# A change to a kernel

A Trainium2 kernel in raw Bass. Each change is traced through the code before it is run; then its result is given, and at the end why.

## The inputs

The reference program's inputs, by name, type and shape:

~~~text
x: float32 [32, 64, 1024]
itok_B_0_15: int32 [32]
condB_coeff: float32 [32]
mask_Bx4096x4096_ik1: int32 [32, 1024, 1024]
L0_cond_weights: float32 [16, 64, 64]
L0_cond2_W: float32 [1024, 1024]
L0_cond2_b: float32 [1024]
L0_ffn_w_int: int8 [1024, 1024]
L0_ffn_w_scale: float32 []
L0_ffn_bias: float32 [1024]
~~~

## The kernel

This version passes the check below. Parts that the changes do not touch are left out, as marked.

~~~python
from contextlib import ExitStack
import numpy as np
import concourse.bass as bass
from concourse import mybir
F32 = mybir.dt.float32
F32R = mybir.dt.float32r
BF16 = mybir.dt.bfloat16
I32 = mybir.dt.int32
I8 = mybir.dt.int8
U32 = mybir.dt.uint32
ALU = mybir.AluOpType
ACT = mybir.ActivationFunctionType
AX = mybir.AxisListType
P = 128
B, C, L = 32, 64, 1024
PAIRS = B * C // P
LAST = PAIRS - 1
HALF = L // 2
KC = L // P
QT = L // 4
TAU = QT + 2
TOPK = 6
NCOND = 16
# ... lines 24 to 34 stand in the diff
          (4, 0), (4, 1), (5, 0), (6, 0), (7, 0), (5, 1), (6, 1), (7, 1))
LOW_DONE = HALVES.index((7, 0))
# ... lines 37 to 42 stand in the diff
    w = 2 * np.pi / L
# ... lines 44 to 51 stand in the diff
def by_dve(t):
    return (t - LEAD) % STEPS in (DVE_STEPS if t >= STEPS + LEAD else DVE_FIRST)
def dve_signs(t):
# ... lines 55 to 57 left out
def linear_halves(p, s):
    if p == LAST - 1 and s >= 5:
# ... lines 60 to 63 left out
        return [(p - 1, h) for h in ((11,), (12,), (13,), (14, 15))[s]]
    return []
LAST_HALVES = {1: (0,), 2: (1,), 3: (2, 3), 4: (4,), 5: (5, 6), 6: (7,), 7: (8, 9), 8: (10,), 9: (11, 12), 10: (13,),
# ... lines 67 to 77 stand in the diff
            place[name] = -(-nc.sbuf_base // 32) * 32
            return ctx.enter_context(nc.sbuf_tensor(name, shape, dt))
        def over(earlier, name, shape, dt, skip=0):
            return nc.alloc_sbuf_tensor_at(name, shape, dt, offset=place[earlier] + skip)
        def ps(name, shape):
            return ctx.enter_context(nc.psum_tensor(name, shape, F32))
        def sem(name):
            return ctx.enter_context(nc.semaphore(name))
        w_hi, w_lo = sb("w_hi", [P, KC, L], F32R), sb("w_lo", [P, KC, L], F32R)
        w_raw = over("w_lo", "w_raw", [P, KC, L], F32)
        h2t = sb("h2t", [P, PAIRS, KC, P], F32)
        ring = sb("ring", [P, R, L], F32R)
# ... lines 90 to 105 stand in the diff
        power_t = sb("power_t", [P, 2, P], BF16)
        other, gap = sb("other", [P, 1], F32), sb("gap", [P, 1], F32)
        clear = sb("clear", [P, 1], BF16)
        flag = sb("flag", [1, 1], I32)
        top = sb("top", [P, 8], F32)
        neg_top = sb("neg_top", [P, 1], F32)
        expo = sb("expo", [P, 8], F32)
        exp_sum = sb("exp_sum", [P, 1], F32)
        prob = sb("prob", [P, 8], F32)
        lag = sb("lag", [P, 8], U32)
        part_sum = sb("part_sum", [P, 2], F32)
        bit_u = over("odd", "bit_u", [P, 10, 8], U32)
        bit, bit_not = (over("odd", name, [P, 10, 8], F32, at) for name, at in (("bit", 320), ("bit_not", 640)))
# ... lines 119 to 143 stand in the diff
        prod = [dif[0], dif[1], lin, ab]
        def quarters(bank):
            return ab[:, bank, :].rearrange("p (k r) -> p k r", k=4)
        def w_bf(k):
            return w_bf_a[:, k, :] if k < KC // 2 else w_bf_b[:, k - KC // 2, :]
# ... lines 149 to 178 stand in the diff
        xt_lo_sb, dve_sign, s_sb, h2_sb, ht_sb, amax_sb, w_lo_sb = map(
            sem, ["xt_lo_sb", "dve_sign", "s_sb", "h2_sb", "ht_sb", "amax_sb", "w_lo_sb"])
        rows_sb, before_last_sb, last_dif1_sb, wq_dve, amax_row_sb, sc_sb, scales = map(
# ... lines 182 to 188 stand in the diff
            def load_mask(u):
                wait(sp, sign_used, 2 * u + 2 - R)
                i = 2 * u % R
                sp.dma_start(ring_i[:, i:i + 2, :], mask_units[u]).then_inc(mask_in[u % (R // 2)], 16)
            def load_cond(pair, b):
                v = sp.value_load(tok[0:1, 2 * pair + b:2 * pair + b + 1], min_val=0, max_val=NCOND - 1)
                if b == 0:
                    wait(sp, y_mm, pair - 1)
                sp.dma_start(cond[pair % 2][rows_of(b), rows_of(b)], cond_w[v]).then_inc(cond_in[pair % 2], 16)
            def load_w(k):
                sp.dma_start(w_raw[:, k, :], w2t[:, k, :]).then_inc(w_in[k], 16)
            sp.dma_start(tok[:], itok.rearrange("(a n) -> a n", a=1)).then_inc(tok_in, 16)
# ... lines 201 to 233 stand in the diff
                        load_cond(m, 1)
# ... lines 235 to 248 stand in the diff
            for i in range(2):
                cols = slice(i * HALF, (i + 1) * HALF)
                sp.wait_ge(last_res, i + 1)
                sp.dma_start(out_rows[LAST][:, cols], x1_of(LAST)[:, cols]).then_inc(stored[3], 16)
            for i in range(4):
                sp.wait_ge(stored[i], 16 * (PAIRS // 4 + (i == 3)))
        @block.tensor
        def _(pe):
            def keep_warm(count, dst, data):
                for _ in range(count):
                    pe.matmul(dst, data[:, 0:P], data, start=True, stop=True)
            def cond_y(m, dst=ab):
                pe.wait_ge(x_in_s[m % 2], 16 * (m // 2 + 1))
                pe.wait_ge(cond_in[m % 2], 32 * (m // 2 + 1))
# ... lines 263 to 265 left out
                for i in range(2):
                    mm = pe.matmul(dst[:, i, :], cond[m % 2][:], x_of(m)[:, i * HALF:(i + 1) * HALF], start=True, stop=True)
                mm.then_inc(y_mm, 1)
            def fold_transposed(n):
                pe.wait_ge(fold_sb, n + 1)
                pe.wait_ge(y_sb, n + 1)
                for c in range(2):
                    mm = pe.matmul(quarters(0)[:, c, :], fold[:, c * P:(c + 1) * P], eye16[:], start=True, stop=True)
                mm.then_inc(dt_mm, 1)
            def spectrum(n):
                pe.wait_ge(dt_sb, n + 1)
                for j in range(2):
                    for c in range(2):
                        mm = pe.matmul(quarters(1)[:, j, :], fwd[:, c, j * P:(j + 1) * P], folded_t[:, c, :],
                                       start=(c == 0), stop=(c == 1))
                mm.then_inc(f_mm, 1)
            def odd_correlation(n):
                pe.wait_ge(sq_sb, n + 1)
                for j in range(2):
                    mm = pe.matmul(ab[:, 0, 0:TAU], power_t[:, j, :], inv[:, j, :], start=(j == 0), stop=(j == 1))
# ... lines 286 to 289 left out
            def transpose_x1(n):
                if n > 0:
                    pe.wait_ge(x1_sb, n + 1)
                if n > 0:
                    wait(pe, ht_sb, 2 * (n - 1))
                for half in range(2):
                    if n == 0:
                        pe.wait_ge(x1_half, half + 1)
                    for c in range(4):
                        k = 4 * half + c
                        mm = pe.transpose(quarters(half)[:, c, :], x_of(n)[:, 2 * P * (k // 2) + k % 2:2 * P * (k // 2 + 1):2], eye[:])
                    mm.then_inc(xt_mm, 1)
            def transpose_h2(o, half, bank):
                pe.wait_ge(h2_sb, 2 * o + 2)
                for c in range(4):
                    k = 4 * half + c
                    mm = pe.transpose(quarters(bank)[:, c, :], h2t[:, o, k, :], eye[:])
                mm.then_inc(ht_mm, 1)
            def difference(p, s):
                t = STEPS * p + s
                par, c = s // KC, s % KC
                if s == 0 or p == 0 and s == KC // 2:
                    halves = 2 if p > 0 or s > 0 else 1
                    pe.wait_ge(xt_hi_sb, 2 * p + halves)
# ... lines 314 to 319 stand in the diff
                    pe.wait_ge(act_sign, act_signs(t))
                lhs = xs[p % 2][:, c, 2 * par:2 * par + 2, :].rearrange("p a r -> p (a r)")
                for i in range(2):
                    mm = pe.matmul(dif[par][:, i, :], lhs, ring[:, t % R, i * HALF:(i + 1) * HALF],
                                   start=(c == 0), stop=(c == KC - 1))
                mm.then_inc(sign_used, 1)
            def linear(p, h):
                k, i = HALVES[h]
                if k == 0:
                    wait(pe, h2_sb, 2 * p - 1 + i)
                if h % 8 == 0:
                    pe.wait_ge(xw_sb, 2 * p + h // 8 + 1)
                if p == 0 and i == 0:
                    pe.wait_ge(w_hi_sb, k + 1)
# ... lines 334 to 337 left out
                cols = slice(i * HALF, (i + 1) * HALF)
                pe.matmul(lin[:, i, :], xw[:, k, :], w_hi[:, k, cols], start=(k == 0), stop=False)
                pe.matmul(lin[:, i, :], xw[:, k, :], w_lo[:, k, cols], start=False, stop=False)
                mm = pe.matmul(lin[:, i, :], lo, w_hi[:, k, cols], start=False, stop=(k == KC - 1))
                if h == 7:
                    mm.then_inc(lin_first, 1)
                if h == LOW_DONE:
                    mm.then_inc(lin_low, 1)
                if h == 15:
                    mm.then_inc(lin_mm, 1)
            def last_linear(h):
                i, k = h // KC, h % KC
                if h == 0 or h == KC // 2:
                    pe.wait_ge(xw_sb, 2 * LAST + h // 4 + 1)
                if h == KC:
                    pe.wait_ge(h2_sb, 2 * LAST)
                dst = (ab[:, 0, :], lin[:, 1, :])[i]
                lo = xs[LAST % 2][:, k, 1:3, :].rearrange("p a r -> p (a r)")
                cols = slice(i * HALF, (i + 1) * HALF)
                pe.matmul(dst, xw[:, k, :], w_hi[:, k, cols], start=(k == 0), stop=False)
                pe.matmul(dst, xw[:, k, :], w_lo[:, k, cols], start=False, stop=False)
                mm = pe.matmul(dst, lo, w_hi[:, k, cols], start=False, stop=(k == KC - 1))
                if k == KC - 1:
                    mm.then_inc(last_lin, 1)
            def linear_at(p, s):
                if p == LAST:
                    for h in LAST_HALVES.get(s, ()):
                        last_linear(h)
# ... lines 366 to 389 stand in the diff
                    difference(p, s)
                    linear_at(p, s)
                    if s == 2 and n < PAIRS:
# ... lines 393 to 410 left out
                    if s == 13 and p == LAST:
                        pe.wait_ge(before_last_sb, 2)
                        pe.wait_ge(ht_sb, 2 * LAST)
                        for half in range(2):
                            for c in range(4):
                                mm = pe.transpose(quarters(half)[:, c, :], h2t[:, LAST, 4 * half + c, :], eye[:])
                            mm.then_inc(ht_mm, 1)
            table = inv[:].rearrange("p a t -> p (a t)")[:, 0:HALF]
            pe.wait_ge(s_sb, B - 1)
            keep_warm(2, dif[0][:, 0, :], table)
            pe.wait_ge(rows_sb, 2)
            for half, there in enumerate([last_dif0_sb, last_dif1_sb]):
                pe.wait_ge(there, 1)
                for k in range(4 * half, 4 * half + 4):
                    mm = pe.matmul(lin[:, half, (k % 4) * C:(k % 4 + 1) * C], last_dif[:, k * P:(k + 1) * P],
                                   both_rows[:], start=True, stop=True)
                mm.then_inc(last_t, 1)
            keep_warm(20, dif[0][:, 0, :], table)
            pe.wait_ge(wq_dve, 3)
            pe.wait_ge(wq_act, 5)
            for pair in range(PAIRS):
                dst, b = prod[pair % 4], pair % 2
                if pair == 0:
                    for k in range(KC):
                        pe.wait_ge(q_sb if k >= KC // 2 else first_q, 1)
                        for i in range(2):
                            mm = pe.matmul(dst[:, i, :], q8[:, b, k, :], w_bf(k)[:, i * HALF:(i + 1) * HALF],
                                           start=(k == 0), stop=(k == KC - 1))
                    mm.then_inc(mm_done, 1)
                    continue
                pe.wait_ge(q_sb, pair + 1)
                wait(pe, acc_sb, pair - 3)
                for i in range(2):
                    for k in range(KC):
                        mm = pe.matmul(dst[:, i, :], q8[:, b, k, :], w_bf(k)[:, i * HALF:(i + 1) * HALF],
                                       start=(k == 0), stop=(k == KC - 1))
                    if pair == LAST:
                        mm.then_inc(last_mm, 1)
                if pair < LAST:
                    mm.then_inc(mm_done, 1)
        @block.scalar
        def _(act):
            def evac_y(m, src=ab):
                act.wait_ge(y_mm, m + 1)
                wait(act, x1_sb, m)
# ... lines 456 to 468 left out
            def xt_high(n):
                wait(act, lin_mm, n - 1)
                for half in range(2):
                    act.wait_ge(xt_mm, 2 * n + half + 1)
# ... lines 473 to 475 left out
            def side_by_side(p, half):
                if half == 0:
                    wait(act, lin_first, p)
                else:
                    wait(act, lin_mm, p)
                ks = slice(4 * half, 4 * half + 4)
                act.wait_ge(xt_hi_sb, 2 * p + half + 1)
                nc.scalar.activation(xw[:, ks, :].rearrange("p k (a r) -> p k a r", a=2), xs[p % 2][:, ks, 0:4:3, :],
                                     ACT.Copy).then_inc(xw_sb, 1)
            def convert(t):
                if t < CHUNKS and not by_dve(t):
                    act.wait_ge(mask_in[t // 2 % (R // 2)], 16 * (t // R + 1))
                    nc.scalar.activation(ring[:, t % R, :], ring_i[:, t % R, :], ACT.Copy, scale=2.0, bias=-1.0)\
                        .then_inc(act_sign, 1)
# ... lines 490 to 515 stand in the diff
            nc.scalar.activation(y[:, 0:HALF], ab[:, 0, :], ACT.Copy).then_inc(y_sb, 1)
            evac_folded(0)
            squares(0)
            convert(0)
            convert(2)
            load_x(2)
# ... lines 522 to 528 stand in the diff
                    if s == 0 and 0 <= o < LAST - 1:
                        scaled_other_part(2 * p - 1)
                    if s == 1 and p < LAST:
# ... lines 532 to 534 left out
                    if s == 4 and p < LAST:
# ... lines 536 to 541 left out
                        xt_high(n)
                    if s == 6 and p > 0 and m < PAIRS:
# ... lines 544 to 553 stand in the diff
                        side_by_side(p, 0)
                        scaled_other_part(2 * p - 1)
                    if s == 2 and p == LAST:
                        side_by_side(p, 1)
# ... lines 558 to 564 stand in the diff
            integer_weights(6)
            integer_weights(7)
            act.wait_ge(scales, 1)
            def round_h2(pair):
                wait(act, q_sb, pair - 1)
                src = h2t[:, pair].rearrange("p k r -> p (k r)")
                parts = [(slice(0, HALF), first_rnd), (slice(HALF, L), rnd_sb)] if pair == 0 else [(slice(0, L), rnd_sb)]
                for cols, done in parts:
                    nc.scalar.activation(rnd[:, pair % 2, cols], src[:, cols], ACT.Identity, bias=magic[:, 0:1],
                                         scale=inv_scale[:, 0:1]).then_inc(done, 1)
            def evac(pair):
                act.wait_ge(mm_done, pair + 1)
                wait(act, scaled_sb, pair - 1)
                nc.scalar.activation(acc[:, pair % 2, :].rearrange("p (n c) -> p n c", n=2), prod[pair % 4][:],
                                     ACT.Copy).then_inc(acc_sb, 1)
# ... lines 580 to 590 left out
        def _(dve):
# ... lines 592 to 612 left out
            def whole_softmax(n):
# ... lines 614 to 664 left out
                with dve.Fori(0, TOPK) as i:
                    src = yq[:]
                    for j in range(10):
                        d, dst = 1 << j, (corr, turned)[j % 2]
                        wait(dve, general, 3 * j)
# ... lines 670 to 672 left out
                        for to, fr in ((slice(0, L - d), slice(d, L)), (slice(L - d, L), slice(0, d))):
                            nc.vector.scalar_tensor_tensor(out=dst[:, to], in0=src[:, fr],
                                                           scalar=bit[:, j, bass.ds(i, 1)], in1=dst[:, to],
                                                           op0=ALU.mult, op1=ALU.add).then_inc(general, 1)
                        src = dst
                    dve.wait_ge(general, 30)
                    nc.vector.scalar_tensor_tensor(out=x_of(n)[:], in0=src, scalar=prob[:, bass.ds(i, 1)],
                                                   in1=x_of(n)[:], op0=ALU.mult, op1=ALU.add).then_inc(general, 1)
                    dve.wait_ge(general, 31)
                    dve.sem_clear(general)
            def make_x1(n):
                dve.wait_ge(flag_mm, n + 1)
                nc.vector.tensor_copy(flag[:], ab[0:1, 0, 0:1]).then_inc(flag_sb, 1)
                dve.wait_ge(flag_sb, n + 1)
                rows = dve.value_load(flag[0:1, 0:1])
                with dve.If(rows < P):
                    whole_softmax(n)
                    if n == 0:
                        dve.nop().then_inc(x1_half, 1)
# ... lines 692 to 700 stand in the diff
                    else:
                        nc.vector.tensor_tensor(x_of(n)[:], x_of(n)[:], y[:], ALU.add).then_inc(general, 1)
# ... lines 703 to 706 left out
            def xt_low(n):
                for half in range(2):
                    dve.wait_ge(xt_hi_sb, 2 * n + half + 1)
                    ks = slice(4 * half, 4 * half + 4)
                    nc.vector.tensor_tensor(xs[n % 2][:, ks, 1:3, :],
                                            quarters(half).rearrange("p k (a r) -> p k a r", a=2),
# ... lines 713 to 719 stand in the diff
                if t < CHUNKS and by_dve(t):
                    dve.wait_ge(mask_in[t // 2 % (R // 2)], 16 * (t // R + 1))
                    nc.vector.tensor_scalar(ring[:, t % R, :], ring_i[:, t % R, :], 2.0, -1.0, ALU.mult, ALU.add)\
                        .then_inc(dve_sign, 1)
            def both_parts(b):
# ... lines 725 to 731 stand in the diff
                dve.wait_ge((lin_low, lin_mm)[i], o + 1)
                cols = slice(i * HALF, (i + 1) * HALF)
                nc.vector.tensor_tensor(h2_of(o)[:, cols], lin[:, i, :], h2_of(o)[:, cols], ALU.add).then_inc(h2_sb, 1)
            def evac_h2(o, half, bank):
                dve.wait_ge(ht_mm, 2 * o + half + 1)
                ks = slice(4 * half, 4 * half + 4)
                nc.vector.tensor_tensor(h2t[:, o, ks, :], quarters(bank),
                                        bias2[:, ks].unsqueeze(2).broadcast_to([P, 4, P]), ALU.add).then_inc(ht_sb, 1)
# ... lines 740 to 746 left out
            def add_last_linear(i):
                dve.wait_ge(last_lin, i + 1)
                dve.wait_ge(s_sb, B - 1)
                dve.wait_ge(zero_rows, 1)
                cols = slice(i * HALF, (i + 1) * HALF)
                part = (ab[:, 0, :], lin[:, 1, :])[i]
                nc.vector.tensor_tensor(h2_of(LAST)[:, cols], part, h2_of(LAST)[:, cols], ALU.add)\
                    .then_inc(before_last_sb, 1)
            def weights_low(k):
                dve.wait_ge(w_hi_sb, k + 1)
                nc.vector.tensor_tensor(w_lo[:, k, :], w_raw[:, k, :], w_hi[:, k, :].bitcast(F32), ALU.subtract)\
                    .then_inc(w_lo_sb, 1)
            def integer_weights(k):
                dve.wait_ge(wq_in[k // (KC // 2)], 16)
                nc.vector.tensor_copy(w_bf(k), w_i8(k)).then_inc(wq_dve, 1)
            nc.vector.memset(warm[:], 1.0).then_inc(warm_sb, 1)
# ... lines 763 to 766 left out
            screen(0)
            make_x1(0)
# ... lines 769 to 779 stand in the diff
                    if p == 0 and s == 13:
                        add_bias(0)
                    if s == 0 and 0 <= o < LAST - 1:
                        both_parts(2 * p - 1)
                    if p > 0 or s + LEAD >= SIGNS_AHEAD:
                        convert(STEPS * p + s + LEAD)
                    if s == 2 and o >= 0:
                        add_linear(o, 0)
                    if s == (4 if p < LAST else 2) and o >= 0:
# ... lines 789 to 796 stand in the diff
                        screen(n)
                    if s == 7 and o >= 0:
# ... lines 799 to 819 left out
            dve.wait_ge(ht_sb, 2 * LAST + 2)
# ... lines 821 to 823 left out
            for half in range(2):
                ks = slice(4 * half, 4 * half + 4)
                dve.wait_ge(last_t, half + 1)
# ... lines 827 to 830 left out
            for half in range(2):
                dve.wait_ge(ht_sb, 2 * LAST + half + 3)
# ... lines 833 to 835 left out
            dve.wait_ge(amax_all_sb, 1)
            nc.vector.tensor_scalar(zero[:], amax_all[:], 0.0, None, ALU.is_equal)
            nc.vector.tensor_scalar(quot[:], amax_all[:], 1.0 / 127.0, None, ALU.mult).then_inc(sc_sb, 1)
            dve.wait_ge(sc_sb, 1)
            nc.vector.scalar_tensor_tensor(out=rest[:], in0=quot[:], scalar=-128.0, in1=amax_all[:],
                                           op0=ALU.mult, op1=ALU.add).then_inc(sc_sb, 1)
            dve.wait_ge(sc_sb, 2)
            nc.vector.tensor_tensor(rest[:], rest[:], quot[:], ALU.add).then_inc(sc_sb, 1)
            dve.wait_ge(sc_sb, 3)
            nc.vector.scalar_tensor_tensor(out=quot[:], in0=rest[:], scalar=1.0 / 127.0, in1=quot[:],
                                           op0=ALU.mult, op1=ALU.add).then_inc(sc_sb, 1)
            dve.wait_ge(sc_sb, 4)
# ... lines 848 to 855 stand in the diff
            def quantize(pair):
                b = pair % 2
                wait(dve, mm_done, pair - 1)
                if pair == 0:
                    for half, (there, low, done) in enumerate([(first_rnd, first_low, first_q), (rnd_sb, low_sb, q_sb)]):
                        part = rnd[:, 0, half * HALF:(half + 1) * HALF]
# ... lines 862 to 872 left out
                nc.vector.tensor_scalar(q8[:, b].rearrange("p k r -> p (k r)"), rnd[:, b, :], MAGIC, None,
                                        ALU.subtract).then_inc(q_sb, 1)
            def finish(pair):
                b = pair % 2
                dve.wait_ge(acc_sb, pair + 1)
                wait(dve, res_sb, pair - 1)
# ... lines 879 to 886 stand in the diff
                if pair >= 2:
                    finish(pair - 2)
            finish(PAIRS - 2)
            dve.wait_ge(res_sb, PAIRS - 2)
            for i in range(2):
                cols = slice(i * HALF, (i + 1) * HALF)
                dve.wait_ge(last_acc, i + 1)
# ... lines 894 to 919 stand in the diff
def kernel(x, itok_B_0_15, condB_coeff, mask_Bx4096x4096_ik1, L0_cond_weights, L0_cond2_W, L0_cond2_b,
           L0_ffn_w_int, L0_ffn_w_scale, L0_ffn_bias):
    import concourse.bacc as bacc
    from concourse.bass_utils import run_bass_kernel_spmd as run
    fwd, inv, eye = screen_tables()
    def rows_to_partitions(a):
# ... lines 926 to 943 stand in the diff
            for k, a in arrays.items()]
    out = nc.dram_tensor("out", (B, C, L), F32, kind="ExternalOutput").ap()
    adaln_attn_ffn(nc, *args, out)
    r = run(nc, [{f"in_{k}": a for k, a in arrays.items()}], core_ids=[0])
    return r.results[0]["out"]
~~~

## The check

Each version is built for the chip and then run in the instruction-level simulator with its race detector on. The run must end, and the outputs must be finite and agree with the reference within bounds. A version can fail by a data race, a semaphore race, a deadlock, NaN or inf, wrong values, a read of memory that it has not written, or a refusal by the build. The simulator fills memory that was never written with NaN and refuses most reads of bytes that still belong to an earlier tile.

## Change 1, to the kernel above

~~~diff
--- before.py
+++ after.py
@@ -24,11 +24,16 @@
 MAGIC = 12582912.0
 STEPS = 2 * KC
 CHUNKS = PAIRS * STEPS
-R = 12
+R = 8
 LEAD = 2
-X1_KEPT = PAIRS - 2
-W1_CHUNK = CHUNKS - 12
-W1_SLOT = W1_CHUNK % R
+ODD_STORED = tuple(range(1, LAST, 2))
+LATE_STORED = (0, 2, 4)
+LATE_BODY = {14: 0, 12: 1, 10: 2}
+ON_CHIP = (6, 8, 10, 12, 14)
+STORED = tuple(sorted(ODD_STORED + LATE_STORED))
+FWD_AT, EYE_AT, B2_AT, INV_AT = 0, QT, QT + P // 2, QT + P // 2 + KC
+TABLE = INV_AT + TAU
+ROW = L + B + 1
 GAP = 104.0
 KEEP = 0.8
 HALVES = ((0, 0), (1, 0), (0, 1), (1, 1), (2, 0), (2, 1), (3, 0), (3, 1),
@@ -37,6 +42,10 @@
 DVE_STEPS = (1, 3, 4, 12, 13, 15)
 DVE_FIRST = (1, 13, 15)
 SIGNS_AHEAD = 4
+def bf16_words(a):
+    bits = np.ascontiguousarray(a, dtype=np.float32).view(np.uint32)
+    half = ((bits + 0x7FFF + ((bits >> 16) & 1)) >> 16).astype(np.uint16)
+    return np.ascontiguousarray(half).view(np.int32)
 def screen_tables():
     t = np.arange(QT) + 0.5
     k = 2 * np.arange(QT) + 1
@@ -44,8 +53,7 @@
     fwd = np.cos(w * np.outer(t, k)).reshape(2, P, QT).transpose(1, 0, 2).reshape(P, 2 * QT)
     inv = np.zeros((P, 2, TAU))
     inv[:, :, :QT + 1] = (2 / L * np.cos(w * np.outer(k, np.arange(QT + 1)))).reshape(2, P, QT + 1).transpose(1, 0, 2)
-    return (np.ascontiguousarray(fwd, dtype=np.float32), inv.reshape(P, 2 * TAU).astype(np.float32),
-            np.eye(P, dtype=np.float32))
+    return bf16_words(fwd), bf16_words(inv.reshape(P, 2 * TAU)), np.eye(P, dtype=np.float32)
 def wait(eng, sem, value):
     if value > 0:
         eng.wait_ge(sem, value)
@@ -67,11 +75,11 @@
                11: (14, 15)}
 def rows_of(b):
     return slice(C * b, C * b + C)
-def adaln_attn_ffn(nc, x_in, itok, coeff, mask, cond_w, w2t, b2, wqt, w_scale, bias, t_fwd, t_inv, t_eye, out):
+def adaln_attn_ffn(nc, x_in, itok, mask, cond_w, w2t, wqt, consts, tables, t_eye, out):
     x_rows = x_in.rearrange("(n a) c t -> n (a c) t", a=2)
     out_rows = out.rearrange("(n a) c t -> n (a c) t", a=2)
     mask_units = mask.rearrange("b (u p k) o -> (b u) p k o", k=2, p=P)
-    x1_dram = nc.dram_tensor("x1_scratch", (X1_KEPT, P, L), F32, kind="Internal").ap()
+    x1_dram = nc.dram_tensor("x1_scratch", (PAIRS, P, L), F32, kind="Internal").ap()
     with ExitStack() as ctx:
         place = {}
         def sb(name, shape, dt):
@@ -90,16 +98,20 @@
         ring_i = over("ring", "ring_i", [P, R, L], I32)
         xs = [sb(f"xs{q}", [P, KC, 4, C], F32R) for q in range(2)]
         xw = sb("xw", [P, KC, P], F32R)
-        x = [sb(f"x{q}", [P, L], F32) for q in range(2)]
+        x_odd = sb("x_odd", [P, L], F32)
+        x_keep = [sb(f"x_keep{i}", [P, L], F32) for i in range(len(ON_CHIP))]
         y = sb("y", [P, L], F32)
         bias_row = sb("bias_row", [P, L], F32)
         eye = sb("eye", [P, P], F32)
         cond = [sb(f"cond{q}", [P, P], F32) for q in range(2)]
-        coef = sb("coef", [P, B], F32)
-        bias2 = sb("bias2", [P, KC], F32)
+        const = sb("const", [P, B + 1], F32)
         tok = sb("tok", [1, B], I32)
-        fwd, inv = sb("fwd", [P, 2, QT], BF16), sb("inv", [P, 2, TAU], BF16)
-        eye16, ones = sb("eye16", [P, P], BF16), sb("ones", [P, 1], BF16)
+        table = sb("table", [P, TABLE], I32)
+        fwd = over("table", "fwd", [P, 2, QT], BF16, 4 * FWD_AT)
+        eye16 = over("table", "eye16", [P, P], BF16, 4 * EYE_AT)
+        bias2 = over("table", "bias2", [P, KC], F32, 4 * B2_AT)
+        inv = over("table", "inv", [P, 2, TAU], BF16, 4 * INV_AT)
+        ones = sb("ones", [P, 1], BF16)
         odd = sb("odd", [P, HALF], F32)
         fold = sb("fold", [P, QT], BF16)
         folded_t = sb("folded_t", [P, 2, P], BF16)
@@ -119,25 +131,24 @@
         spare = [over(f"xs{q}", f"spare{q}", [P, 2, L], F32) for q in range(2)]
         amax_cols = sb("amax_cols", [P, PAIRS + 2], F32)
         both_rows = sb("both_rows", [P, C], F32)
-        wsc, magic = sb("wsc", [P, 1], F32), sb("magic", [P, 1], F32)
+        magic = sb("magic", [P, 1], F32)
         amax, amax_all, zero, rest, quot, xsc, inv_scale, both32 = (
             over("odd", name, [P, 1], F32, 32 * i) for i, name in enumerate(
                 ["amax", "amax_all", "zero", "rest", "quot", "xsc", "inv_scale", "both32"]))
         both = over("odd", "both", [P, 1], BF16, 32 * 8)
-        fwd_in = over("h2t", "fwd_in", [P, 2 * QT], F32, 11 * 4 * L)
-        inv_in = over("h2t", "inv_in", [P, 2 * TAU], F32, 14 * 4 * L)
-        x_pair2 = over("h2t", "x_pair2", [P, L], F32, 13 * 4 * L)
+        x_late = [over("h2t", f"x_late{i}", [P, L], F32, (LAST - i) * 4 * L) for i in range(len(LATE_STORED))]
         warm = over("h2t", "warm", [P, HALF], BF16, 12 * 4 * L)
-        w_words = [over("y", "w_words0", [P, KC // 2, L // 4], I32),
-                   over("ring", "w_words1", [P, KC // 2, L // 4], I32, W1_SLOT * 4 * L)]
+        row = over("h2t", "row", [1, ROW], F32, 10 * 4 * L)
+        ones_row = over("h2t", "ones_row", [1, P], F32, 9 * 4 * L)
+        w_words = [over("y", "w_words0", [P, KC // 2, L // 4], I32), over("bias_row", "w_words1", [P, KC // 2, L // 4], I32)]
         w_bf_a = over("xs0", "w_bf_a", [P, KC // 2, L], BF16)
-        w_bf_b = over("ring", "w_bf_b", [P, KC // 2, L], BF16, 6 * 4 * L)
-        rnd = over("ring", "rnd", [P, 2, L], F32, 8 * 4 * L)
+        w_bf_b = over("w_lo", "w_bf_b", [P, KC // 2, L], BF16, 6 * 4 * L)
         q8 = over("ring", "q8", [P, 2, KC, P], BF16)
         acc = over("ring", "acc", [P, 2, L], BF16, 4 * L)
         scaled = over("ring", "scaled", [P, 2, L], BF16, 2 * 4 * L)
-        last_dif = over("ring", "last_dif", [P, L], F32, (W1_SLOT + 1) * 4 * L)
-        back = over("w_hi", "back", [P, PAIRS, L], F32)
+        rnd = over("ring", "rnd", [P, 2, L], F32, 3 * 4 * L)
+        last_dif = over("ring", "last_dif", [P, L], F32, 5 * 4 * L)
+        back = over("w_hi", "back", [P, len(STORED), L], F32)
         dif = [ps(f"dif{q}", [P, 2, HALF]) for q in range(2)]
         lin = ps("lin", [P, 2, HALF])
         ab = ps("ab", [P, 2, HALF])
@@ -149,30 +160,31 @@
         def w_i8(k):
             return w_words[k // (KC // 2)][:].bitcast(I8)[:, k % (KC // 2), :]
         def x_of(pair):
-            return x_pair2 if pair == 2 else x[pair % 2]
+            if pair in LATE_STORED:
+                return x_late[LATE_STORED.index(pair)]
+            return x_keep[ON_CHIP.index(pair)] if pair in ON_CHIP else x_odd
         def h2_of(pair):
             return h2t[:, pair].rearrange("p k r -> p (k r)")
         def x1_of(pair):
-            return x[pair - X1_KEPT][:] if pair >= X1_KEPT else back[:, pair, :]
-        tok_in, fwd_land, inv_land, eye_in, const_in, bias_in = map(
-            sem, ["tok_in", "fwd_land", "inv_land", "eye_in", "const_in", "bias_in"])
+            return back[:, STORED.index(pair), :] if pair in STORED else x_of(pair)[:]
+        tok_in, table_in, eye_in, row_in = map(sem, ["tok_in", "table_in", "eye_in", "row_in"])
         x_in_s = [sem("x_in0"), sem("x_in1")]
         cond_in = [sem("cond_in0"), sem("cond_in1")]
         w_in = [sem(f"w_in{k}") for k in range(KC)]
         mask_in = [sem(f"mask_in{i}") for i in range(R // 2)]
-        x1_stored = [sem("x1_stored0"), sem("x1_stored1")]
-        wq_in, scale_in = [sem("wq_in0"), sem("wq_in1")], sem("scale_in")
-        x1_back = [sem(f"x1_back{i}") for i in range(X1_KEPT)]
+        odd_stored, late_stored = sem("odd_stored"), [sem(f"late_stored{i}") for i in range(len(LATE_STORED))]
+        wq_in = [sem("wq_in0"), sem("wq_in1")]
+        x1_back = [sem(f"x1_back{i}") for i in range(len(STORED))]
         stored = [sem(f"stored{i}") for i in range(4)]
-        y_mm, dt_mm, f_mm, corr_mm, flag_mm, xt_mm, ht_mm = map(
-            sem, ["y_mm", "dt_mm", "f_mm", "corr_mm", "flag_mm", "xt_mm", "ht_mm"])
+        row_mm, y_mm, dt_mm, f_mm, corr_mm, flag_mm, xt_mm, ht_mm = map(
+            sem, ["row_mm", "y_mm", "dt_mm", "f_mm", "corr_mm", "flag_mm", "xt_mm", "ht_mm"])
         sign_used, lin_first, lin_low, lin_mm = map(sem, ["sign_used", "lin_first", "lin_low", "lin_mm"])
         last_lin, last_t, mm_done, last_mm = map(sem, ["last_lin", "last_t", "mm_done", "last_mm"])
         y_sb, dt_sb, sq_sb, exp_sb, xt_hi_sb, xw_sb, act_sign, dif_sb, w_hi_sb = map(
             sem, ["y_sb", "dt_sb", "sq_sb", "exp_sb", "xt_hi_sb", "xw_sb", "act_sign", "dif_sb", "w_hi_sb"])
         last_dif0_sb, wq_act, first_rnd, rnd_sb, acc_sb, last_acc = map(
             sem, ["last_dif0_sb", "wq_act", "first_rnd", "rnd_sb", "acc_sb", "last_acc"])
-        y_half, x1_half = sem("y_half"), sem("x1_half")
+        bias_sb, const_sb, y_half, x1_half = map(sem, ["bias_sb", "const_sb", "y_half", "x1_half"])
         warm_sb, odd_sb, fold_sb, other_sb, gap_sb, clear_sb, flag_sb, top_sb, x1_sb, xb_sb, general = map(
             sem, ["warm_sb", "odd_sb", "fold_sb", "other_sb", "gap_sb", "clear_sb", "flag_sb", "top_sb", "x1_sb",
                   "xb_sb", "general"])
@@ -182,7 +194,7 @@
             sem, ["rows_sb", "before_last_sb", "last_dif1_sb", "wq_dve", "amax_row_sb", "sc_sb", "scales"])
         first_low, first_q, low_sb, q_sb, scaled_sb, res_sb, last_scaled, last_res = map(
             sem, ["first_low", "first_q", "low_sb", "q_sb", "scaled_sb", "res_sb", "last_scaled", "last_res"])
-        pool_const, table_sb, zero_rows, amax_all_sb = map(sem, ["pool_const", "table_sb", "zero_rows", "amax_all_sb"])
+        pool_const, ones_sb, zero_rows, amax_all_sb = map(sem, ["pool_const", "ones_sb", "zero_rows", "amax_all_sb"])
         block = ctx.enter_context(nc.Block())
         @block.sync
         def _(sp):
@@ -201,33 +213,24 @@
             sp.wait_ge(tok_in, 16)
             sp.wait_ge(pool_const, 2)
             load_cond(0, 0)
-            load_cond(0, 1)
             load_mask(0)
             load_cond(1, 0)
             load_cond(1, 1)
+            load_w(0)
+            load_w(1)
             load_mask(1)
-            load_w(0)
             load_mask(2)
-            load_w(1)
+            load_w(2)
             load_mask(3)
-            load_w(2)
-            load_mask(4)
             load_w(3)
-            load_mask(5)
-            load_w(4)
-            load_w(5)
             for p in range(PAIRS):
                 n, m = p + 1, p + 2
                 for s in range(STEPS):
                     t = STEPS * p + s + R
                     if t < CHUNKS and s % 2 == 1:
                         load_mask(t // 2)
-                    if p == 0 and s == 1:
-                        sp.dma_start(bias_row[:], bias.rearrange("(a n) -> a n", a=1).broadcast_to([P, L]))\
-                            .then_inc(bias_in, 16)
-                    if p == 0 and s == 3:
-                        load_w(6)
-                        load_w(7)
+                    if p == 0 and s in (1, 3, 5, 7):
+                        load_w(4 + s // 2)
                     if s == 2 and m < PAIRS:
                         load_cond(m, 0)
                     if s == 4 and m < PAIRS:
@@ -235,14 +238,15 @@
                     if s == 11 and p == PAIRS - 2:
                         sp.wait_ge(x1_sb, PAIRS)
                         sp.dma_start(w_words[0][:], wqt[:, 0:KC // 2, :]).then_inc(wq_in[0], 16)
-                    if s == 5 and p == LAST:
-                        sp.wait_ge(sign_used, W1_CHUNK + 1)
+                    if s == 1 and p == LAST:
+                        sp.wait_ge(xb_sb, PAIRS)
                         sp.dma_start(w_words[1][:], wqt[:, KC // 2:KC, :]).then_inc(wq_in[1], 16)
             sp.wait_ge(last_lin, 2)
-            sp.wait_ge(x1_stored[0], 16 * (X1_KEPT // 2))
-            sp.wait_ge(x1_stored[1], 16 * (X1_KEPT // 2))
-            for pair in range(X1_KEPT):
-                sp.dma_start(back[:, pair, :], x1_dram[pair]).then_inc(x1_back[pair], 16)
+            sp.wait_ge(odd_stored, 16 * len(ODD_STORED))
+            for i in range(len(LATE_STORED)):
+                sp.wait_ge(late_stored[i], 16)
+            for i, pair in enumerate(STORED):
+                sp.dma_start(back[:, i, :], x1_dram[pair]).then_inc(x1_back[i], 16)
             for pair in range(PAIRS - 1):
                 sp.wait_ge(res_sb, pair + 1)
                 sp.dma_start(out_rows[pair], x1_of(pair)).then_inc(stored[pair % 4], 16)
@@ -314,6 +318,8 @@
                     pe.wait_ge(xt_lo_sb, 2 * p + halves)
                 if c == 0:
                     wait(pe, s_sb, 2 * p + par - 1)
+                if c == 0 and p == 0:
+                    pe.wait_ge((const_sb, bias_sb)[par], 1)
                 if by_dve(t):
                     pe.wait_ge(dve_sign, dve_signs(t))
                 else:
@@ -366,24 +372,32 @@
                 else:
                     for pair, h in linear_halves(p, s):
                         linear(pair, h)
+            def spread_row():
+                pe.wait_ge(ones_sb, 2)
+                pe.wait_ge(row_in, 16)
+                pe.matmul(dif[0][:, 1, 0:B + 1], ones_row[:], row[:, L:ROW], start=True, stop=True).then_inc(row_mm, 1)
+                for i in range(2):
+                    mm = pe.matmul(dif[1][:, i, :], ones_row[:], row[:, i * HALF:(i + 1) * HALF], start=True, stop=True)
+                mm.then_inc(row_mm, 1)
             pe.wait_ge(warm_sb, 1)
-            keep_warm(10, dif[1][:, 0, :], warm[:])
+            keep_warm(10, dif[0][:, 0, :], warm[:])
+            spread_row()
+            keep_warm(6, dif[0][:, 0, :], warm[:])
             cond_y(0)
-            keep_warm(8, dif[1][:, 0, :], warm[:])
-            pe.wait_ge(table_sb, 2)
+            keep_warm(8, dif[0][:, 0, :], warm[:])
+            pe.wait_ge(table_in, 16)
             fold_transposed(0)
-            keep_warm(3, dif[1][:, 0, :], warm[:])
-            pe.wait_ge(table_sb, 3)
+            keep_warm(3, dif[0][:, 0, :], warm[:])
             spectrum(0)
-            keep_warm(3, dif[1][:, 0, :], warm[:])
-            pe.wait_ge(table_sb, 4)
+            keep_warm(3, dif[0][:, 0, :], warm[:])
             odd_correlation(0)
-            keep_warm(4, dif[1][:, 0, :], warm[:])
+            keep_warm(4, dif[0][:, 0, :], warm[:])
             count_clear(0)
             cond_y(1, lin)
-            keep_warm(4, dif[1][:, 0, :], warm[:])
+            keep_warm(4, dif[0][:, 0, :], warm[:])
+            pe.wait_ge(eye_in, 16)
             transpose_x1(0)
-            keep_warm(6, dif[1][:, 0, :], warm[:])
+            keep_warm(6, dif[0][:, 0, :], warm[:])
             for p in range(PAIRS):
                 o, n, m = p - 1, p + 1, p + 2
                 for s in range(STEPS):
@@ -490,26 +504,36 @@
             def scaled_other_part(b):
                 act.wait_ge(sign_used, KC * b + KC)
                 r, other_rows = rows_of(b % 2), rows_of(1 - b % 2)
+                if LAST - b // 2 < len(LATE_STORED):
+                    act.wait_ge(late_stored[LAST - b // 2], 16)
                 nc.scalar.activation(h2_of(b // 2)[r, :].rearrange("p (n c) -> p n c", n=2), dif[b % 2][other_rows],
-                                     ACT.Copy, scale=coef[other_rows, b:b + 1]).then_inc(dif_sb, 1)
+                                     ACT.Copy, scale=const[other_rows, b:b + 1]).then_inc(dif_sb, 1)
             def integer_weights(k):
                 act.wait_ge(wq_in[k // (KC // 2)], 16)
                 nc.scalar.activation(w_bf(k), w_i8(k), ACT.Copy).then_inc(wq_act, 1)
             def load_x(pair):
-                if pair > 2:
-                    act.wait_ge(x1_stored[pair % 2], 16 * (pair // 2))
+                if pair % 2 == 1:
+                    wait(act, odd_stored, 16 * (pair // 2))
                 act.dma_start(x_of(pair)[:], x_rows[pair]).then_inc(x_in_s[pair % 2], 16)
-            def store_x1(n):
+            def store_odd(n):
                 act.wait_ge(xb_sb, n + 1)
-                act.dma_start(x1_dram[n], x_of(n)[:]).then_inc(x1_stored[n % 2], 16)
+                act.dma_start(x1_dram[n], x_of(n)[:]).then_inc(odd_stored, 16)
+            def store_late(i):
+                act.wait_ge(xb_sb, LATE_STORED[i] + 1)
+                act.dma_start(x1_dram[LATE_STORED[i]], x_late[i][:]).then_inc(late_stored[i], 16)
             load_x(0)
+            act.dma_start(table[:], tables).then_inc(table_in, 16)
+            act.dma_start(row[:], consts).then_inc(row_in, 16)
+            act.wait_ge(tok_in, 16)
+            act.wait_ge(pool_const, 2)
+            v = act.value_load(tok[0:1, 1:2], min_val=0, max_val=NCOND - 1)
+            act.dma_start(cond[0][rows_of(1), rows_of(1)], cond_w[v]).then_inc(cond_in[0], 16)
+            load_x(1)
             act.dma_start(eye[:], t_eye).then_inc(eye_in, 16)
-            act.dma_start(fwd_in[:], t_fwd).then_inc(fwd_land, 16)
-            act.dma_start(inv_in[:], t_inv).then_inc(inv_land, 16)
-            load_x(1)
-            act.dma_start(coef[:], coeff.rearrange("(a n) -> a n", a=1).broadcast_to([P, B])).then_inc(const_in, 16)
-            act.dma_start(bias2[:], b2).then_inc(const_in, 16)
-            act.dma_start(wsc[:], w_scale.rearrange("(a n) -> a n", a=1).broadcast_to([P, 1])).then_inc(scale_in, 16)
+            act.wait_ge(row_mm, 1)
+            nc.scalar.activation(const[:], dif[0][:, 1, 0:B + 1], ACT.Copy).then_inc(const_sb, 1)
+            act.wait_ge(row_mm, 2)
+            nc.scalar.activation(bias_row[:].rearrange("p (n c) -> p n c", n=2), dif[1][:], ACT.Copy).then_inc(bias_sb, 1)
             act.wait_ge(y_mm, 1)
             nc.scalar.activation(y[:, HALF:L], ab[:, 1, :], ACT.Copy).then_inc(y_half, 1)
             act.wait_ge(odd_sb, 1)
@@ -522,7 +546,7 @@
             exponentials(0)
             xt_high(0)
             evac_y(1, lin)
-            act.wait_ge(const_in, 32)
+            act.wait_ge(const_sb, 1)
             for p in range(PAIRS):
                 o, n, m = p - 1, p + 1, p + 2
                 for s in range(STEPS):
@@ -544,10 +568,10 @@
                         load_x(m)
                     if s == 15 and m < PAIRS:
                         evac_y(m)
-                    if s == 15 and n < X1_KEPT:
-                        store_x1(n)
-                    if s == 14 and p == 0:
-                        store_x1(0)
+                    if s == 15 and n in ODD_STORED:
+                        store_odd(n)
+                    if s == 7 and p in LATE_BODY:
+                        store_late(LATE_BODY[p])
                     if p > 0 or s + LEAD >= SIGNS_AHEAD:
                         convert(STEPS * p + s + LEAD)
                     if s == 0 and p == LAST:
@@ -558,7 +582,7 @@
                     if s == 9:
                         scaled_other_part(2 * p)
                     if p == LAST and s in (12, 13, 14):
-                        act.wait_ge(sign_used, CHUNKS - STEPS + 8)
+                        act.wait_ge(last_lin, 2)
                         integer_weights(s - 9)
             act.wait_ge(sign_used, CHUNKS)
             nc.scalar.activation(last_dif[:, 0:HALF], dif[1][:, 0, :], ACT.Copy).then_inc(last_dif0_sb, 1)
@@ -692,9 +716,9 @@
                         dve.nop().then_inc(x1_half, 1)
                 with dve.Else():
                     if n == 0:
-                        nc.vector.tensor_tensor(x[0][:, 0:HALF], x[0][:, 0:HALF], y[:, 0:HALF], ALU.add)\
+                        nc.vector.tensor_tensor(x_of(0)[:, 0:HALF], x_of(0)[:, 0:HALF], y[:, 0:HALF], ALU.add)\
                             .then_inc(x1_half, 1)
-                        nc.vector.tensor_tensor(x[0][:, HALF:L], x[0][:, HALF:L], y[:, HALF:L], ALU.add)\
+                        nc.vector.tensor_tensor(x_of(0)[:, HALF:L], x_of(0)[:, HALF:L], y[:, HALF:L], ALU.add)\
                             .then_inc(x1_half, 1)
                         dve.nop().then_inc(top_sb, 1)
                         dve.wait_ge(x1_half, 2)
@@ -713,7 +737,7 @@
                                             xs[n % 2][:, ks, 0:4:3, :].bitcast(F32), ALU.subtract).then_inc(xt_lo_sb, 1)
             def add_bias(n):
                 if n == 0:
-                    dve.wait_ge(bias_in, 16)
+                    dve.wait_ge(bias_sb, 1)
                 dve.wait_ge(xt_mm, 2 * n + 2)
                 nc.vector.tensor_tensor(x_of(n)[:], x_of(n)[:], bias_row[:], ALU.add).then_inc(xb_sb, 1)
             def convert(t):
@@ -725,7 +749,7 @@
                 dve.wait_ge(dif_sb, b + 1)
                 r = rows_of(b % 2)
                 part = h2_of(b // 2)[r, :].rearrange("p (n c) -> p n c", n=2)
-                nc.vector.scalar_tensor_tensor(out=part, in0=dif[b % 2][r], scalar=coef[r, b:b + 1], in1=part,
+                nc.vector.scalar_tensor_tensor(out=part, in0=dif[b % 2][r], scalar=const[r, b:b + 1], in1=part,
                                                op0=ALU.mult, op1=ALU.add).then_inc(s_sb, 1)
             def add_linear(o, i):
                 dve.wait_ge(s_sb, 2 * o + 2)
@@ -769,11 +793,12 @@
             xt_low(0)
             convert(3)
             folds(1)
-            dve.wait_ge(const_in, 32)
+            dve.wait_ge(const_sb, 1)
+            dve.wait_ge(table_in, 16)
             dve.wait_ge(eye_in, 16)
             nc.vector.tensor_tensor(both_rows[:], eye[:, 0:C], eye[:, C:P], ALU.add).then_inc(rows_sb, 1)
             dve.wait_ge(rows_sb, 1)
-            nc.vector.tensor_scalar(both_rows[:], both_rows[:], coef[:, B - 1:B], None, ALU.mult).then_inc(rows_sb, 1)
+            nc.vector.tensor_scalar(both_rows[:], both_rows[:], const[:, B - 1:B], None, ALU.mult).then_inc(rows_sb, 1)
             for p in range(PAIRS):
                 o, n, m = p - 1, p + 1, p + 2
                 for s in range(STEPS):
@@ -789,8 +814,8 @@
                         add_linear(o, 1)
                     if s == 1 and p == LAST:
                         both_parts(2 * p - 1)
-                    if p == 0 and s in (2, 3, 5, 6, 10, 11, 14):
-                        weights_low({2: 0, 3: 1, 5: 2, 6: 3, 10: 4, 11: 5, 14: 6}[s])
+                    if p == 0 and s in (1, 2, 4, 6, 8, 11, 14):
+                        weights_low({1: 0, 2: 1, 4: 2, 6: 3, 8: 4, 11: 5, 14: 6}[s])
                     if p == 1 and s == 0:
                         weights_low(7)
                     if s == 7 and n < PAIRS:
@@ -848,8 +873,7 @@
             nc.vector.tensor_tensor(xsc[:], quot[:], zero[:], ALU.add).then_inc(sc_sb, 1)
             dve.wait_ge(sc_sb, 5)
             nc.vector.reciprocal(inv_scale[:], xsc[:]).then_inc(scales, 1)
-            dve.wait_ge(scale_in, 16)
-            nc.vector.tensor_tensor(both[:], xsc[:], wsc[:], ALU.mult).then_inc(sc_sb, 1)
+            nc.vector.tensor_tensor(both[:], xsc[:], const[:, B:B + 1], ALU.mult).then_inc(sc_sb, 1)
             dve.wait_ge(sc_sb, 6)
             nc.vector.tensor_copy(both32[:], both[:]).then_inc(sc_sb, 1)
             dve.wait_ge(sc_sb, 7)
@@ -879,8 +903,8 @@
                 nc.vector.tensor_scalar(scaled[:, b, :], acc[:, b, :], both32[:, 0:1], None, ALU.mult)\
                     .then_inc(scaled_sb, 1)
                 dve.wait_ge(scaled_sb, pair + 1)
-                if pair < X1_KEPT:
-                    dve.wait_ge(x1_back[pair], 16)
+                if pair in STORED:
+                    dve.wait_ge(x1_back[STORED.index(pair)], 16)
                 nc.vector.tensor_tensor(x1_of(pair), scaled[:, b, :], x1_of(pair), ALU.add).then_inc(res_sb, 1)
             for pair in range(PAIRS):
                 quantize(pair)
@@ -894,26 +918,19 @@
                 nc.vector.tensor_scalar(scaled[:, 1, cols], acc[:, 1, cols], both32[:, 0:1], None, ALU.mult)\
                     .then_inc(last_scaled, 1)
                 dve.wait_ge(last_scaled, i + 1)
-                nc.vector.tensor_tensor(x[1][:, cols], scaled[:, 1, cols], x[1][:, cols], ALU.add).then_inc(last_res, 1)
+                nc.vector.tensor_tensor(x_of(LAST)[:, cols], scaled[:, 1, cols], x_of(LAST)[:, cols], ALU.add).then_inc(last_res, 1)
         @block.gpsimd
         def _(pool):
             for q in range(2):
                 nc.gpsimd.memset(cond[q][:], 0.0).then_inc(pool_const, 1)
+            nc.gpsimd.memset(ones_row[:], 1.0).then_inc(ones_sb, 1)
+            nc.gpsimd.memset(ones[:], 1.0).then_inc(ones_sb, 1)
             nc.gpsimd.memset(magic[:], MAGIC)
-            nc.gpsimd.memset(ones[:], 1.0).then_inc(table_sb, 1)
-            pool.wait_ge(eye_in, 16)
-            nc.gpsimd.tensor_copy(eye16[:], eye[:]).then_inc(table_sb, 1)
-            pool.wait_ge(fwd_land, 16)
-            nc.gpsimd.tensor_copy(fwd[:].rearrange("p k o -> p (k o)"), fwd_in[:]).then_inc(table_sb, 1)
-            pool.wait_ge(inv_land, 16)
-            nc.gpsimd.tensor_copy(inv[:].rearrange("p k o -> p (k o)"), inv_in[:]).then_inc(table_sb, 1)
             for k in range(KC):
-                if k == 0:
-                    pool.wait_ge(table_sb, 4)
                 wait(pool, w_hi_sb, k)
                 pool.wait_ge(w_in[k], 16)
                 nc.gpsimd.tensor_copy(w_hi[:, k, :], w_raw[:, k, :]).then_inc(w_hi_sb, 1)
-            pool.wait_ge(w_hi_sb, KC)
+            pool.wait_ge(late_stored[0], 16)
             nc.gpsimd.memset(h2_of(LAST)[C:P, :], 0.0).then_inc(zero_rows, 1)
             pool.wait_ge(amax_row_sb, 1)
             nc.gpsimd.partition_all_reduce(amax_all[:], amax[:], P, bass.bass_isa.ReduceOp.max).then_inc(amax_all_sb, 1)
@@ -926,18 +943,18 @@
         return np.ascontiguousarray(a.reshape(KC, P, L).transpose(1, 0, 2))
     def row_pairs_to_partitions(a):
         return np.ascontiguousarray(a.reshape(KC // 2, P, 2, L).transpose(1, 0, 2, 3).reshape(P, KC, L))
+    b2 = np.ascontiguousarray(np.asarray(L0_cond2_b, dtype=np.float32).reshape(KC, P).T)
     arrays = {
         "x": np.ascontiguousarray(x),
         "itok": np.ascontiguousarray(itok_B_0_15),
-        "coeff": np.ascontiguousarray(condB_coeff),
         "mask": np.ascontiguousarray(mask_Bx4096x4096_ik1),
         "cond_w": np.ascontiguousarray(L0_cond_weights),
         "w2t": row_pairs_to_partitions(np.asarray(L0_cond2_W).T),
-        "b2": np.ascontiguousarray(np.asarray(L0_cond2_b).reshape(KC, P).T),
         "wqt": rows_to_partitions(np.asarray(L0_ffn_w_int).T).view(np.int32),
-        "w_scale": np.ascontiguousarray(np.asarray(L0_ffn_w_scale).reshape(1)),
-        "bias": np.ascontiguousarray(L0_ffn_bias),
-        "t_fwd": fwd, "t_inv": inv, "t_eye": eye,
+        "consts": np.concatenate([np.asarray(a, dtype=np.float32).reshape(-1)
+                                  for a in (L0_ffn_bias, condB_coeff, L0_ffn_w_scale)])[None],
+        "tables": np.ascontiguousarray(np.concatenate([fwd, bf16_words(eye), b2.view(np.int32), inv], axis=1)),
+        "t_eye": eye,
     }
     nc = bacc.Bacc("TRN2", target_bir_lowering=False, num_devices=1, dynamic_dma_scratch_size=1024)
     args = [nc.dram_tensor(f"in_{k}", a.shape, mybir.dt.from_np(a.dtype), kind="ExternalInput").ap()
~~~

### Trace

1. The diff, in order.
- Constants: `R` 12 to 8, `X1_KEPT`/`W1_*` gone, new pair lists, table offsets, `ROW = 1057`.
- Host: `bf16_words` packs the tables; kernel arguments change.
- SBUF: `x` becomes `x_odd` and five `x_keep`; `const`, `table` and its views are new; `x_late`, `row`, `ones_row` lie over `h2t`; `w_words1` is over `bias_row`, `w_bf_b` over `w_lo`; `rnd` and `last_dif` move; `back` has 10 slots.
- Semaphores: `odd_stored`, `late_stored`, `row_mm`, `const_sb`, `bias_sb`, `ones_sb`, `table_in`, `row_in`.
- SP: mask and weight load order, step and wait of the `w_words[1]` load, waits before `back`.
- PE: `spread_row`, warm-up to `dif[0]` bank 0, new first-difference waits.
- ACT: one `cond` load, two evacuations, odd/late stores, a `last_lin` wait.
- DVE: new waits, `weights_low` steps, `const` operands. Pool: conversions gone, a new wait before the zeroing.

2. Space. The ring shrinks by 4 × 4096 = 16384 B. The x buffers go from 2 to 6 rows, plus 16384 B. Small tensors, padded to 32: before, `coef` 128, `bias2` 32, `fwd` 1024, `inv` 1032 to 1056, `eye16` 256, `wsc` 32, in all 2528. After, `const` 132 to 160 and `table` 586 × 4 = 2344 to 2368, in all 2528. Net growth is zero, so space closes.

3. Table layout. Word offsets are `fwd` 0, `eye16` 256, `bias2` 320, `inv` 328, end 328 + 258 = 586. Host widths are 512/2 = 256, 128/2 = 64, 8 and 516/2 = 258, concatenated in that order. Byte offsets 1024, 1280 and 1312 are multiples of 32. PE does `pe.wait_ge(table_in, 16)` before `fold_transposed(0)`; DVE waits for it before its main loop, which covers `bias2`. The later PE name `table = inv[:]...` is local to that function, which never reads the outer one.

4. `row` at slot 10 of `h2t`: 1057 × 4 = 4228 B, so it reaches 132 B into slot 11. Does it touch `warm`? That is at slot 12, `ones_row` at slot 9, `x_late` at 15, 14, 13. Nothing overlaps.

5. `spread_row`. `ones_row` is [1,128], `row` is [1,n], both fp32 on partition 0, so K = 1. The outputs are 33 columns in `dif[0]` bank 1 and 512 in each bank of `dif[1]`, each within one bank. `ones_sb` 2 covers both memsets, so the later reads of `ones` are covered too. `consts` is bias, coefficients, scale, so `const[:, b]` is a coefficient and `const[:, B]` the scale.

6. Can ACT's reading collide with PE? The Trainium skill's PSUM page says two engines in one bank and quadrant at once is an error, reads included. ACT reads `dif[0]` bank 1 after `row_mm` 1, when PE may be writing `dif[1]`, then bank 0 of `dif[0]` by `keep_warm`. ACT reads `dif[1]` after `row_mm` 2, and every following warm-up goes to `dif[0][:, 0, :]`. The first true writes wait for `(const_sb, bias_sb)[par]`: t = 0 for `const_sb`, t = 8 for `bias_sb`. No collision.

7. Ring of 8. Prologue masks 0..3 fill slots 0..7. In the loop, p=0 s=1 gives t=9, u=4, wait `sign_used` 2, slots 0,1, semaphore 0; conversion of t=8 waits 16·2. In the middle, u=64 waits for 122: chunks 120 and 121 are used. Last is p=15 s=7, t=255, u=127, wait 248. Each load follows consumption of its predecessor, so no two share a semaphore in flight.

8. Does SP close a cycle with the weights? `load_w(4..7)` come after `sign_used` 2, 4, 6, 8. DVE wants k=4 at s=8 and k=5 at s=11; chunks 0..7 need converts issued at loop step 5 or earlier, and weights 0..3 come in the prologue. `load_cond(2, 0)` needs only `y_mm` 1. The exact steps in `linear_halves` are partly left out, but the printed tail for p-1 starts at half 11, and DVE has k=6 at s=14 and k=7 at p=1 s=0. No cycle appears.

9. `cond[0]`, second block: ACT waits `tok_in` and `pool_const` 2, then adds 16 to `cond_in[0]`; SP adds the other 16. PE waits for the full 32. The next addition, for pair 2, waits `y_mm` 1, which follows that wait. The total is unambiguous.

10. x buffers. Odd: `load_x(3)` waits `odd_stored` 16, `load_x(15)` waits 112 = 7 stores, pairs 1..13. Each store waits `xb_sb`, itself after the transposes. Even pairs each have their own storage, so no reuse wait is owed. `x_in_s[0]` from pair 2 to 4: `evac_y(2)` at p=0 s=15 precedes `load_x(4)` in p=2 on ACT, so the 32 has been met.

11. `x_late` against `h2t`. Pair 4 is in slot 13, stored at p=10; slot 13 is first written by `scaled_other_part(26)`, where 15 - 13 = 2 selects `late_stored[2]`. Pair 2, slot 14: stored at p=12, written at p=14. Pair 0, slot 15: stored at p=14, written at p=15 by b=30 and by Pool's memset. Both wait `late_stored[0]`. DVE's second part follows `dif_sb`. The memset's `w_hi_sb` wait gives way to the one for `late_stored[0]`.

12. Tail overlays. `back` is 40 KiB over `w_hi` and the first 8 KiB of `w_lo`; `w_bf_b` is the last 8 KiB, 24 to 32. Disjoint. SP writes `back` after `last_lin` 2, and ACT's k=3,4,5 wait for the same, with 6 and 7 later. DVE makes three others by `wq_dve` 3; its steps are left out, but ACT's five are 3..7. k=3 lies over `xs0`, last read for pair 14 by p=14 s=15, before `last_lin` 2.

13. Does ACT's `last_lin` wait at s=12 block PE? `last_lin` 2 comes with h=15 at s=11. The remaining ACT-side signs: t=254 and 255 give 12 and 13, both in `DVE_STEPS`. `scaled_other_part(30)` was at s=9. PE can reach s=11 without ACT's s=12.

14. `w_words[1]` waits `xb_sb` 16, after the last printed reader of `bias_row`, and has 4096 B. Ring overlays: `q8` slot 0, `acc` 1, `scaled` 2, `rnd` 3-4, `last_dif` 5. ACT writes `last_dif` after `sign_used` 256. DVE's half is left out, but it copies the `dif[1]` result completed by that same last chunk. `rnd` and the rest follow `scales`.

15. Return path. `STORED` has 10 pairs; SP waits 112 and each late 16, then loads `back[:, i]`; `finish` uses the same index. Pairs 6..14 even stay in `x_keep`, and 15 in `x_odd`, as the last addition names. `magic` is still set before Pool's `w_hi_sb` increments, far ahead of its use. `eye` is waited for before `transpose_x1(0)` and by DVE.

16. Nothing found fails. The riskiest new access is the first residual rows living in `h2t` slots 13..15; `act.wait_ge(late_stored[LAST - b // 2], 16)` and Pool's `pool.wait_ge(late_stored[0], 16)` close it. What remains open is in the left-out lines. The forecast is a pass.

Verdict before the run: it passes the check (chance of passing: 83 in 100).

### Result

The version read memory that it had not written, or went out of bounds.

~~~text
RuntimeError: Attempt to read data for sbuf tensor eye16_52 (id: 30) accessed memory that's potentially conflicting with
  - table (line 87, 
~~~

## Trying a fix

The message refuses a read named `eye16_52` (id 30) because its bytes conflict with `table`, attributed to line 87; it is cut there. `eye16` starts 1280 - 256 = 1024 bytes into `table` and holds 256 bytes, as step 3 counted. The only write is the change's DMA to `table[:]`; nothing writes through `eye16`. The wait for `table_in` settles time, but not ownership. `fold_transposed(0)` is the first printed read of any of the four overlays; `fwd`, `inv` and `bias2` have the same slip. The kernel's other overlays at printed places are filled under the names by which they are read. A repair must read through the tensor that the DMA fills. Bitcast views of `table` do this as `w_i8` does, and keep the single packed load; four separate loads would give it up.

~~~diff
--- before.py
+++ after.py
@@ -108,8 +108,9 @@
         tok = sb("tok", [1, B], I32)
         table = sb("table", [P, TABLE], I32)
-        fwd = over("table", "fwd", [P, 2, QT], BF16, 4 * FWD_AT)
-        eye16 = over("table", "eye16", [P, P], BF16, 4 * EYE_AT)
-        bias2 = over("table", "bias2", [P, KC], F32, 4 * B2_AT)
-        inv = over("table", "inv", [P, 2, TAU], BF16, 4 * INV_AT)
+        table_bf = table[:].bitcast(BF16)
+        fwd = table_bf[:, 2 * FWD_AT:2 * EYE_AT].rearrange("p (k o) -> p k o", k=2)
+        eye16 = table_bf[:, 2 * EYE_AT:2 * B2_AT]
+        bias2 = table[:].bitcast(F32)[:, B2_AT:INV_AT]
+        inv = table_bf[:, 2 * INV_AT:2 * TABLE].rearrange("p (k o) -> p k o", k=2)
         ones = sb("ones", [P, 1], BF16)
         odd = sb("odd", [P, HALF], F32)
@@ -275,5 +276,5 @@
                 pe.wait_ge(y_sb, n + 1)
                 for c in range(2):
-                    mm = pe.matmul(quarters(0)[:, c, :], fold[:, c * P:(c + 1) * P], eye16[:], start=True, stop=True)
+                    mm = pe.matmul(quarters(0)[:, c, :], fold[:, c * P:(c + 1) * P], eye16, start=True, stop=True)
                 mm.then_inc(dt_mm, 1)
             def spectrum(n):
@@ -430,5 +431,5 @@
                                 mm = pe.transpose(quarters(half)[:, c, :], h2t[:, LAST, 4 * half + c, :], eye[:])
                             mm.then_inc(ht_mm, 1)
-            table = inv[:].rearrange("p a t -> p (a t)")[:, 0:HALF]
+            table = inv.rearrange("p a t -> p (a t)")[:, 0:HALF]
             pe.wait_ge(s_sb, B - 1)
             keep_warm(2, dif[0][:, 0, :], table)
~~~

All four tables now belong to the tensor that the DMA writes, with unchanged bytes: bf16 columns 0 to 512, 512 to 640 and 656 to 1172, and fp32 columns 320 to 328. Space and semaphore counts stay the same. The risks are a left-out use that needs a tensor handle, and a later fault in the rearranged buffers that this early refusal hid. The printed order of their reads and writes looks closed, so a pass is more likely than not. Chance of passing: 77 in 100.

The patched version passed the check.

The run confirms that all four names work as views of `table`; the patched version was not run on a chip. The patch only quiets the check: the bytes, offsets, DMA and waits are the same, and no order is added. It gives up no overlap and no part of the change, and the printed lines show no other place to mend. No run tested the dropped `[:]` in the other two hunks alone.

## Why change 1 failed

The check's wording decides: most reads through one tensor of bytes that belong to another are refused, whatever semaphore orders the two. Before the change, the Pool's copies and a DMA to `bias2` wrote each table under its own name. By the code, a chip would read the intended words in either version: the offsets are element-aligned, and `table_in` at 16 means that the data has landed, as the Trainium skill's DMA page states.

The trace in hindsight. Step 3 went wrong. It worked out that the offsets "are multiples of 32", matched the host's concatenation and quoted `pe.wait_ge(table_in, 16)`, then took placement plus a semaphore as enough. It never asked under which name the bytes were written.

The other printed overlays show the contrast: `w_raw` is filled by `load_w` and read as `w_raw`, and `ring_i` is filled by `load_mask` and read as `ring_i`. Step 1 noted "Pool: conversions gone" without following to the readers that copies such as `nc.gpsimd.tensor_copy(eye16[:], eye[:])` had given `eye16`, `fwd` and `inv` their writer.

The sums in steps 2, 4, 7 and 12 recount correctly. Step 16's "Nothing found fails" falls with step 3. The `x_late` rows, which it called the riskiest access, were left alone and the patched version passed.

To carry over. When bytes are written under one name and read under another, by a DMA or by an engine, check whether the name that is read is a view of the written tensor or a separate tensor allocated at the same address. This checker refuses most reads of the second kind even when offsets and waits are right.
